# A change to a kernel

A Trainium2 kernel in Tile. Each change is traced through the code before it is run; then its result is given, and at the end why.

## The reference

~~~python
import numpy as np
import jax
import jax.numpy as jnp
def _softmax(x, axis=-1):
    return jax.nn.softmax(x, axis=axis)
def _gelu(x):
    return jax.nn.gelu(x, approximate=True)
def _silu(x):
    return jax.nn.silu(x)
def _sigmoid(x):
    return jax.nn.sigmoid(x)
def _layernorm(x, axis=-1, eps=1e-05):
    m = jnp.mean(x, axis=axis, keepdims=True)
    v = jnp.var(x, axis=axis, keepdims=True)
    return (x - m) / jnp.sqrt(v + eps)
def _scatter_add(tgt, idx, src, axis=0):
    return tgt.at[idx].add(src)
def _segment_sum(src, seg, n):
    return jax.ops.segment_sum(src, seg, n)
kernel_name = 'mk_adaln_ffn_d1_seqx_r4_50c2d7'
def setup_inputs(seed: int=0):
    np.random.seed(seed)
    _w = jnp.asarray
    def _rec_inputs():
        import jax
        import jax.numpy as jnp
        _rk = jax.random.key(seed)
        x = -1.394e-06 + 0.9999 * jax.random.normal(jax.random.fold_in(_rk, 1), (16, 256, 512), jnp.float32)
        _lenS = 256 - jax.random.randint(jax.random.fold_in(_rk, 7), (16,), 0, max(1, 256 // 4) + 1, jnp.int32)
        _lenS2 = 256 - jax.random.randint(jax.random.fold_in(_rk, 8), (16,), 0, max(1, 256 // 4) + 1, jnp.int32)
        cond_2048 = -0.00499425 + 1.0058 * jax.random.normal(jax.random.fold_in(_rk, 11), (16, 512), jnp.float32)
        return (x, cond_2048)
    x, cond_2048 = _rec_inputs()
    def _L0_cond_setup():
        import jax, jax.numpy as jnp
        import numpy as np
        B, T, D = (16, 128, 512)
        key = jax.random.key(seed)
        k0, k1, k2, k3 = jax.random.split(key, 4)
        scale = 1.0 / np.sqrt(D)
        return {'initial_state': jax.random.normal(k0, (B, D), jnp.float32), 'inputs': jax.random.normal(k1, (B, T, D), jnp.float32), 'W_ih': jax.random.normal(k2, (D, 3 * D), jnp.float32) * scale, 'W_hh': jax.random.normal(k3, (D, 3 * D), jnp.float32) * scale, 'b_ih': jnp.zeros((3 * D,), jnp.float32), 'b_hh': jnp.zeros((3 * D,), jnp.float32)}
    _L0_cond_all = _L0_cond_setup()
    _L0_cond_in = {k: v for k, v in _L0_cond_all.items() if k in ('W_ih', 'W_hh', 'b_ih', 'b_hh')}
    del _L0_cond_all
    def _L0_ffn_setup():
        import jax, jax.numpy as jnp
        import numpy as np
        NUM_EXPERTS = 16
        C = 1.0
        key = jax.random.key(seed)
        k1, k2, k3 = jax.random.split(key, 3)
        b, s, h = (4, 512, 512)
        return {'x': jax.random.normal(k1, (b, s, h), dtype=jnp.float32), 'router_w': jax.random.normal(k2, (h, NUM_EXPERTS), dtype=jnp.float32) * 0.02, 'router_b': jnp.zeros((NUM_EXPERTS,), dtype=jnp.float32), 'expert_w': jax.random.normal(k3, (h, h), dtype=jnp.float32) * 0.02, 'expert_b': jnp.zeros((h,), dtype=jnp.float32)}
    _L0_ffn_all = _L0_ffn_setup()
    _L0_ffn_in = {k: v for k, v in _L0_ffn_all.items() if k in ('router_w', 'router_b', 'expert_w', 'expert_b')}
    del _L0_ffn_all
    return {'x': x, 'cond_2048': cond_2048, 'L0_cond_W_ih': _L0_cond_in['W_ih'], 'L0_cond_W_hh': _L0_cond_in['W_hh'], 'L0_cond_b_ih': _L0_cond_in['b_ih'], 'L0_cond_b_hh': _L0_cond_in['b_hh'], 'L0_ffn_router_w': _L0_ffn_in['router_w'], 'L0_ffn_router_b': _L0_ffn_in['router_b'], 'L0_ffn_expert_w': _L0_ffn_in['expert_w'], 'L0_ffn_expert_b': _L0_ffn_in['expert_b']}
def reference(x, cond_2048, L0_cond_W_ih, L0_cond_W_hh, L0_cond_b_ih, L0_cond_b_hh, L0_ffn_router_w, L0_ffn_router_b, L0_ffn_expert_w, L0_ffn_expert_b):
    import jax
    import jax.numpy as jnp
    def _L0_cond_ref(initial_state, inputs, W_ih, W_hh, b_ih, b_hh):
        import jax, jax.numpy as jnp
        import numpy as np
        B, T, D = (16, 128, 512)
        def cell(h, x):
            gi = x @ W_ih + b_ih
            gh = h @ W_hh + b_hh
            i_r, i_z, i_n = jnp.split(gi, 3, axis=-1)
            h_r, h_z, h_n = jnp.split(gh, 3, axis=-1)
            r = jax.nn.sigmoid(i_r + h_r)
            z = jax.nn.sigmoid(i_z + h_z)
            n = jnp.tanh(i_n + r * h_n)
            h_new = (1.0 - z) * n + z * h
            return (h_new, h_new)
        xs = jnp.swapaxes(inputs, 0, 1)
        _, hs = jax.lax.scan(cell, initial_state, xs)
        return jnp.swapaxes(hs, 0, 1)
    def _L0_ffn_ref(x, router_w, router_b, expert_w, expert_b):
        import jax, jax.numpy as jnp
        import numpy as np
        NUM_EXPERTS = 16
        C = 1.0
        b, s, h = x.shape
        bs = b * s
        k = min(int(bs * C / NUM_EXPERTS), bs)
        xf = x.reshape(bs, h)
        logits = xf @ router_w + router_b
        S = jax.nn.softmax(logits, axis=-1)
        G, idx = jax.lax.top_k(S.T, k)
        tokens = xf[idx]
        out = jnp.einsum('ekh,hd->ekd', tokens, expert_w) + expert_b
        weighted = G[..., None] * out
        y = jnp.zeros((bs, h), dtype=x.dtype).at[idx.reshape(-1)].add(weighted.reshape(-1, h))
        return y.reshape(b, s, h)
    x = x + _L0_ffn_ref(_L0_cond_ref(cond_2048, x, L0_cond_W_ih, L0_cond_W_hh, L0_cond_b_ih, L0_cond_b_hh), L0_ffn_router_w, L0_ffn_router_b, L0_ffn_expert_w, L0_ffn_expert_b)
    return x
_drawn_inputs = setup_inputs
def setup_inputs(seed=0):
    import zlib
    import numpy as np
    out = dict(_drawn_inputs(seed))
    spreads = {'L0_cond_b_ih': (0.0, 0.8),
     'L0_cond_b_hh': (0.0, 0.8),
     'L0_ffn_router_b': (0.0, 0.8),
     'L0_ffn_expert_b': (0.0, 0.718)}
    factors = {'cond_2048': 8.0, 'L0_cond_W_hh': 4.561, 'L0_ffn_router_w': 3.627}
    for name, (base, spread) in spreads.items():
        noise = np.random.default_rng([zlib.crc32(name.encode()), seed]).standard_normal(out[name].shape)
        drawn = base * np.exp(spread * noise) if base else spread * noise
        out[name] = jnp.asarray(drawn.astype(out[name].dtype))
    for name, factor in factors.items():
        out[name] = (out[name] * factor).astype(out[name].dtype)
    return out
~~~

## The kernel

This version passes the check below. Parts that the changes do not touch are left out, as marked.

~~~python
from contextlib import ExitStack
import concourse.bass as bass
import concourse.tile as tile
from concourse import mybir
from concourse.masks import make_identity
from concourse._compat import with_exitstack
F32 = mybir.dt.float32
BF16 = mybir.dt.bfloat16
F16 = mybir.dt.float16
I32 = mybir.dt.int32
AF = mybir.ActivationFunctionType
ALU = mybir.AluOpType
AX = mybir.AxisListType
@with_exitstack
def kernel_body(
    ctx: ExitStack,
    tc: tile.TileContext,
    x: bass.AP,
    cond: bass.AP,
    w_ih: bass.AP,
    w_hh: bass.AP,
    b_ih: bass.AP,
# ... lines 23 to 28 left out
):
    nc = tc.nc
    B, T, D = x.shape
    E = router_w.shape[1]
    P = 128
    QD = 32
    KC = D // P
    TG = P // B
    NG = T // TG
    TOPK = min(B * T // E, B * T)
    const = ctx.enter_context(tc.tile_pool(name="const", bufs=1))
    xs = const.tile([P, NG, D], F32, name="xs")
    ht = const.tile([P, NG, KC, P], F32, name="ht")
    HD = D // 2
    ewr = const.tile([P, KC, E + D], F32, name="ewr")
    wih = const.tile([P, KC, 3, D], F32, name="wih")
    lg = const.tile([P, E, NG], F32, name="lg")
    eb = const.tile([P, D], F32, name="eb")
    tot = const.tile([P, NG], F32, name="tot")
    QG = NG * E // P
    GH = P // E
    NQ = T // 4
    N_EARLY = 10
    HEAD_FILL, PLACE = 2, 122
    ident = const.tile([P, P], F32, name="ident")
    same_f = const.tile([P, P], F32, name="same_f")
    same_h = const.tile([P, P], F16, name="same_h")
    row_of = const.tile([P, GH], F32, name="row_of")
    ones_b = const.tile([P, B], F32, name="ones_b")
    zero = xs[:, NG - 1, D - P // 2 :].bitcast(BF16)
    nc.gpsimd.memset(zero, 0.0)
    make_identity(nc, ident)
    def make_masks():
        nc.gpsimd.memset(ones_b, 1.0)
        shift = GH.bit_length() - 1
        at = xs[:, 10, 0:3].bitcast(I32)
        nc.gpsimd.iota(at[:, 0:1], pattern=[[0, 1]], base=0, channel_multiplier=1)
        nc.vector.tensor_single_scalar(at[:, 1:2], at[:, 0:1], shift, ALU.logical_shift_right)
        nc.vector.tensor_single_scalar(at[:, 2:3], at[:, 0:1], GH - 1, ALU.bitwise_and)
        at_f = xs[:, 11, 0:3]
        nc.vector.tensor_copy(at_f, at)
        to_i = xs[:, 11, P : 3 * P].bitcast(I32).rearrange("p (o e h) -> p o e h", o=2, h=GH)
        nc.gpsimd.iota(to_i[:, 0, :, :], pattern=[[1, E], [0, GH]], base=0, channel_multiplier=0)
        nc.gpsimd.iota(to_i[:, 1, :, :], pattern=[[0, E], [1, GH]], base=0, channel_multiplier=0)
        to = xs[:, 10, P : 3 * P].rearrange("p (o n) -> p o n", o=2)
        nc.vector.tensor_copy(to, to_i.rearrange("p o e h -> p o (e h)"))
        nc.vector.tensor_scalar(same_f, to[:, 0, :], at_f[:, 1:2], None, ALU.is_equal)
        nc.vector.tensor_copy(same_h, same_f)
        nc.vector.tensor_scalar(row_of, to[:, 1, 0:GH], at_f[:, 2:3], None, ALU.is_equal)
    def begin_sums(bank):
        n = bank.shape[-1]
        nc.tensor.matmul(
            bank, zero, zero[:, 0:E].unsqueeze(1).to_broadcast([P, n // E, E]), start=True, stop=True
        )
    early_groups = list(range(N_EARLY))
    late_groups = [g for g in range(NG) if g not in early_groups]
    AHEAD = 6
    RING = NG - 5
    LATE_X = N_EARLY + 6
    def wide(g):
        return ht[:, g, :, :].rearrange("p k d -> p (k d)")
    ps_m = ctx.enter_context(tc.tile_pool(name="ps_m", bufs=2, space=bass.MemoryType.PSUM))
    ps_x = ctx.enter_context(tc.tile_pool(name="ps_x", bufs=1, space=bass.MemoryType.PSUM))
    def late_part(g, pe, k, cols):
        for j in range(KC):
            q = slice(QD * j, QD * (j + 1))
            nc.tensor.matmul(
                pe[q, cols],
                ht[:, g, k, q],
                ewr[:, k, E:][:, cols],
                start=False,
                stop=(k == KC - 1),
                tile_position=(0, QD * j),
                skip_group_check=True,
            )
    whole, halves_d = slice(0, D), [slice(0, HD), slice(HD, D)]
    lo, hi = halves_d
    pairs = [(g, g + 1) for g in range(N_EARLY, NG - 4, 2)]
    pool_of = [(ps_x, "x0"), (ps_x, "x1"), (ps_m, "pe"), (ps_m, "pe")]
    gated = []
    def new_bank(i, which):
        pool, tag = pool_of[2 * (i % 2) + which]
        return pool.tile([P, D], F32, name=tag, tag=tag)
# ... lines 112 to 114 left out
    N_SETS = 3
    def set_of(ap):
        return [ap[:, HD * m : HD * (m + 1)].rearrange("p (k n) -> p k n", k=2) for m in range(4)]
    homes = [10, 12, 14, 2, 4]
    made = [set_of(xs[:, g : g + 2, :].rearrange("p g d -> p (g d)")) for g in homes]
    made += [set_of(room[:, 8 * HD + 4 * HD * i :]) for i in range(N_SETS)]
    parted = [room[:, 8 * HD + 4 * HD * N_SETS + HD * i :][:, 0:HD] for i in range(2)]
    parted.append(room[:, 11 * HD + 4 * HD * N_SETS :][:, 0:HD])
    eb_d = room[:, 10 * HD + 4 * HD * N_SETS :][:, 0:HD]
    def expert_block(h, cols):
        return ewr[:, 2 * h : 2 * h + 2, E:][:, :, cols]
    def mix(i):
        b11, b12, b21, b22 = (expert_block(h, cols) for h in range(2) for cols in (lo, hi))
        one, other = ((b12, b11), (b22, mixed[0]), (b22, b12), (b21, mixed[1]))[i]
        nc.vector.tensor_tensor(mixed[i], one, other, ALU.subtract)
    def state_block(g, h):
        return ht[:, g, 2 * h : 2 * h + 2, :]
    def make(i, m):
        g, g_ = pairs[i]
        a11, a12, a21, a22 = (state_block(at, h) for at in (g, g_) for h in range(2))
        s1, s2, s3, s4 = made[i]
        dst, one, other, op = (
            (s1, a21, a22, ALU.add),
            (s2, s1, a11, ALU.subtract),
            (s3, a11, a21, ALU.subtract),
            (s4, a12, s2, ALU.subtract),
        )[m]
        nc.vector.tensor_tensor(dst, one, other, op)
    banks_of = {}
    def bank_of(i, which):
        if (i, which) not in banks_of:
            banks_of[i, which] = new_bank(i, which)
        return banks_of[i, which]
    def region(i, name):
        which, half = {"a": (0, lo), "d": (0, lo), "e": (0, hi), "b": (1, lo), "c": (1, hi)}[name]
        return bank_of(i, which)[:, half]
    def preset_a(i):
        nc.scalar.copy(region(i, "a"), eb[:, lo])
    def preset_e(i):
        nc.scalar.copy(region(i, "e"), eb_d)
    def copy_of(i, dst, src):
        to = region(i, dst)
        nc.scalar.copy(to, region(i, src))
    ready = [g for g in early_groups if g not in range(2, 6)] + [2, 3, 4, 5]
    unsummed = []
    def drain(i, names):
        g, g_ = pairs[i]
        part = parted[i]
        for name in names:
            if name == "e":
                nc.scalar.copy(part, region(i, "e"))
                continue
            at, cols = {"a": (g, lo), "c": (g, hi), "d": (g_, lo), "b": (g_, hi)}[name]
            to = wide(at)[:, cols]
            if cols == lo or not gated:
                nc.scalar.copy(to, region(i, name))
                if cols == hi:
                    unsummed.append((at, part))
            else:
                nc.vector.tensor_tensor(to, region(i, name), part, ALU.add)
                ready.append(at)
    def add_part():
        at, part = unsummed.pop(0)
        nc.vector.tensor_tensor(wide(at)[:, hi], wide(at)[:, hi], part, ALU.add)
        ready.append(at)
    in_turn = (0, 1, 3, 2)
    while_x = [(i, m) for i in range(len(homes)) for m in in_turn]
    ahead = [(i, m) for i in range(len(homes), len(pairs)) for m in in_turn]
    def load_tokens(g):
        nc.sync.dma_start(out=xs[:, g, :], in_=x[:, g * TG : (g + 1) * TG, :])
    def extra():
        if ahead and not (unsummed and len(ahead) % 2):
            make(*ahead.pop(0))
        elif unsummed:
            add_part()
    last_sums = {}
    last_items = [(g, whole) for g in range(NG - 4, NG - 1)] + [(NG - 1, lo), (NG - 1, hi)]
    def end_of(i):
        drain(i, "db")
        if i + 2 < len(pairs):
            preset_a(i + 2)
            preset_e(i + 2)
        else:
            rest = last_items[2:4] if i + 2 == len(pairs) else last_items[4:]
            later.extend((lambda n=n: new_bank(i, n), item) for n, item in enumerate(rest))
    later = []
    def preset_last():
        bank, (g, cols) = later.pop(0)
        pe = bank()
        nc.scalar.copy(pe[:, cols], eb[:, cols])
        last_sums[g, cols.start] = pe
    def after(n, i):
        if n == 1:
            copy_of(i, "b", "a")
        elif n == 2:
            drain(i, "a")
        elif n == 3:
            drain(i, "c")
        elif n == 4:
            end_of(i)
        elif n == 5:
            drain(i, "e")
        elif n == 6:
            copy_of(i, "c", "b")
        else:
            copy_of(i, "d", "b")
            if i < len(homes):
                for g in range(homes[i], homes[i] + 2):
                    load_tokens(g)
    todo = []
    by_hand = [True]
    def catch_up():
        while todo:
            n, i = todo[0]
            del todo[0]
            after(n, i)
    def expert_product(n, i):
        g, g_ = pairs[i]
        s1, s2, s3, s4 = made[i]
        name, lhs, rhs = {
            1: ("a", state_block(g, 0), expert_block(0, lo)),
            2: ("a", state_block(g, 1), expert_block(1, lo)),
            3: ("c", s4, expert_block(1, hi)),
            4: ("d", state_block(g_, 1), mixed[3]),
            5: ("e", s1, mixed[0]),
            6: ("b", s2, mixed[1]),
            7: ("b", s3, mixed[2]),
        }[n]
        dst = region(i, name)
        for k in range(2):
            at = 0
            while at < HD:
                n_cols = HD - at if left[0] > 1 else min(P, HD - at)
                part = slice(at, at + n_cols)
                for j in range(KC):
                    q = slice(QD * j, QD * (j + 1))
                    nc.tensor.matmul(
                        dst[q, part],
                        lhs[:, k, q],
                        rhs[:, k, part],
                        start=False,
                        stop=(k == 1),
                        tile_position=(0, QD * j),
                        skip_group_check=True,
                    )
                at += n_cols
                left[0] -= n_cols // P
                if k == 1 and at == HD:
                    todo.append((n, i))
                    if not by_hand:
                        catch_up()
                yield
    def last_product(item, ks=range(KC)):
        g, cols = last_items[item]
        pe = last_sums[g, cols.start]
        for k in ks:
            late_part(g, pe, k, cols)
            if k == KC - 1:
                apply, send = gated
                apply(g, cols, pe[:, cols])
                send(g, cols)
            yield
    def late_parts():
        for n in (1, 5, 2, 6):
            yield from expert_product(n, 0)
        for i in range(len(pairs)):
            if i + 1 < len(pairs):
                for n, of in ((1, i + 1), (3, i), (7, i), (5, i + 1), (4, i), (2, i + 1), (6, i + 1)):
                    yield from expert_product(n, of)
            else:
                yield from last_product(0, range(0, 1))
                yield from expert_product(3, i)
                yield from expert_product(7, i)
                preset_last()
                yield from last_product(0, range(1, 2))
                yield from expert_product(4, i)
                preset_last()
        yield from last_product(0, range(2, KC))
        for item in range(1, len(last_items)):
            while later:
                preset_last()
            yield from last_product(item)
    parts = late_parts()
    left = [0]
    def expert_for(halves):
        left[0] += halves
        while left[0] > 0:
            next(parts)
    with (
        tc.tile_pool(name="wts", bufs=1) as wts,
        tc.tile_pool(name="xa", bufs=1) as xap,
        tc.tile_pool(name="xT", bufs=2) as xtp,
        tc.tile_pool(name="gates", bufs=1) as gp,
        tc.tile_pool(name="states", bufs=1) as sp,
        tc.tile_pool(name="ps_g", bufs=1, space=bass.MemoryType.PSUM) as ps_g,
    ):
        hs = sp.tile([P, KC, 2 * TG + 1, B], F32, name="hs")
        def slot(s):
            return 1 + (s - 1) % (2 * TG) if s else 0
        whh = wts.tile([P, KC, 3, D], F32, name="whh")
        bias = wts.tile([P, 4, P], F32, name="bias")
        ring = xs[:, RING:, :].rearrange("p g d -> p (g d)")[:, 0 : AHEAD * 3 * P].rearrange(
            "p (s g d) -> p s g d", g=3, d=P
        )
        W2 = 3 * D // 2
        C2 = 3 * P // 2
        spare = xs[:, RING:, :].rearrange("p g d -> p (g d)")[:, AHEAD * 3 * P : AHEAD * 3 * P + C2]
        t_flat = xs[:, RING - 9 : RING, :].rearrange("p g d -> p (g d)").rearrange(
            "p (t k n) -> p t k n", t=3, n=W2
        )
        t1, t2, nt4 = (t_flat[:, i] for i in range(3))
        sums = xs[:, RING - 10, :].rearrange("p (i m n) -> p i m n", i=4, m=2)
        rb = wts.tile([P, E], F32, name="rb")
        b_raw = xs[0:2, 3:6, :]
        b_n = xs[0:1, 6, :]
        c0 = xs[0:B, 7, :]
        ones = wts.tile([2, QD], F32, name="ones")
        nc.vector.memset(ones, 1.0)
        r_bank, n_bank, z_bank, l_bank = (ps_g.tile([P, D], F32, name=f"gates{i}") for i in range(4))
        x_bank0, x_bank1 = (ps_x.tile([P, D], F32, name=f"x{i}", tag=f"x{i}") for i in range(2))
# ... lines 335 to 337 left out
        def quadrant(j, m=QD):
            return slice(QD * j, QD * j + m)
        def columns(ap, j):
            return ap.rearrange("p (c j i) -> p j c i", j=KC, i=QD)[:, j]
        xT = {}
        def load_xa(g, xa, j, qs):
            for o in range(2):
                q = QD * j + B * o
                qs[o].dma_start(
                    out=xa[q : q + B],
                    in_=x[:, g * TG + o : (g + 1) * TG : 2, j * P : (j + 1) * P],
                )
        def load_x(g, j, s):
            cols = slice(j * P, (j + 1) * P)
            nc.gpsimd.tensor_copy(xs[0:1, g, cols][:, 0:1], hs[0:1, 0, slot(s), 0:1])
            nc.sync.dma_start(out=xs[:, g, cols], in_=x[:, g * TG : (g + 1) * TG, cols])
        def new_xa():
            return xap.tile([P, TG // 2, P], F32, name="xa")
        def turn_x(g, xa, pairs=slice(0, TG // 2)):
            if g not in xT:
                xT[g] = xtp.tile([P, TG // 2, P], F32, name="xt")
            nc.vector.transpose(
                xT[g][:, pairs, :].rearrange("p q (c r) -> p q c r", c=KC),
                xa[:, pairs, :].rearrange("p q (i c) -> p q c i", c=KC),
            )
        queues = (nc.sync, nc.scalar)
        ET = mybir.EngineType
        dummy = gp.tile([1, 1], F32, name="dummy")
        with tc.manual_schedule(engines={ET.SP, ET.Activation, ET.Pool}):
            def load_gate(gate, queue, ks=slice(0, KC)):
                queue.dma_start(
                    out=whh[:, ks, gate, :],
                    in_=w_hh[:, gate * D : (gate + 1) * D].rearrange("(c p) n -> p c n", c=KC)[:, ks, :],
                )
            def load_k(k, queue, cols):
                queue.dma_start(
                    out=wih[:, k].rearrange("p g d -> p (g d)")[:, cols],
                    in_=w_ih.rearrange("(p c) n -> p c n", c=KC)[:, k, cols],
                )
            half_k, third_k = 3 * D // 2, 2 * D
            nc.gpsimd.dma_start(out=c0, in_=cond)
            nc.sync.dma_start(out=xs[:, 0, :], in_=x[:, 0:TG, :])
            for k, at in enumerate((third_k, half_k, half_k, third_k)):
                load_k(k, nc.scalar, slice(0, at))
                if k == KC - 1:
                    nc.sync.dma_start(out=xs[:, 1, :], in_=x[:, TG : 2 * TG, :])
                load_k(k, nc.sync, slice(at, 3 * D))
            for gate in (0, 2, 1):
                for queue, ks in ((nc.scalar, slice(0, KC // 2)), (nc.sync, slice(KC // 2, KC))):
                    load_gate(gate, queue, ks)
            xa_next = new_xa()
            for c in range(KC):
                load_xa(2, xa_next, c, (nc.sync, nc.sync))
            nc.scalar.activation(dummy, ones[0:1, 0:1], AF.Sigmoid)
            for dst, src in (
# ... lines 393 to 395 left out
            ):
                nc.gpsimd.dma_start(out=dst, in_=src)
        def load_expert(part, s):
            first = (rb if part > KC else eb if part == KC else ewr[:, part])[0:1, 0:1]
            nc.gpsimd.tensor_copy(first, hs[0:1, 0, slot(s), 0:1])
            if part > KC:
                nc.sync.dma_start(out=rb, in_=router_b.rearrange("(o e) -> o e", o=1).to_broadcast([P, E]))
            elif part == KC:
                nc.sync.dma_start(out=eb, in_=expert_b.rearrange("(o d) -> o d", o=1).to_broadcast([P, D]))
            else:
                rows = slice(P * part, P * (part + 1))
                nc.sync.dma_start(out=ewr[:, part, 0:E], in_=router_w[rows, :])
                nc.sync.dma_start(out=ewr[:, part, E:], in_=expert_w[rows, :])
        def biases(bank):
            for i, rows in enumerate((b_raw[:, 0, :], b_raw[:, 1, :], b_raw[0:1, 2, :], b_n)):
                for j in range(KC):
                    nc.tensor.matmul(
                        bank[quadrant(j), P * i : P * (i + 1)],
                        ones[0 : rows.shape[0]],
                        columns(rows, j),
                        start=False,
                        stop=True,
                        tile_position=(0, QD * j),
                        skip_group_check=True,
                    )
        turned = gp.tile([P, P], F32, name="nT")
        def of_step(ap, odd):
            return ap.rearrange("p (c q b) -> p c q b", q=2, b=B)[:, :, odd, :]
        def gather(g, k):
            n = TG - 1 if g == NG - 1 else TG
            at = slot(g * TG + 1)
            nc.scalar.copy(
                ht[:, g, k, :].rearrange("p (b t) -> p b t", t=TG)[:, :, 0:n],
                hs[:, k, at : at + n, :].rearrange("p t b -> p b t"),
            )
        def logits(pl, ks, groups=range(KC), t=slice(0, TG)):
            by_t = lambda ap: ap.rearrange("p (b t) -> p b t", t=TG)[:, :, t]
            for k in ks:
                for g in groups:
                    q = quadrant(g % KC, E)
                    n = slice(0, P) if t == slice(0, TG) else None
                    nc.tensor.matmul(
                        pl[q, n] if n else by_t(pl[q]),
# ... lines 439 to 459 left out
        def less_max(h, pl):
            l = gp.tile([P, KC, QD], F32, name="l")
            nc.vector.transpose(l.rearrange("p c e -> p (c e)"), pl)
            nc.vector.tensor_tensor(
                l[:, :, 0:E], l[:, :, 0:E], rb.unsqueeze(1).to_broadcast([P, KC, E]), ALU.add
            )
            mx = gp.tile([P, KC], F32, name="mx")
            nc.vector.tensor_reduce(mx, l[:, :, 0:E], AX.X, ALU.max)
            nc.vector.tensor_tensor(
                lg[:, :, KC * h : KC * (h + 1)],
                l[:, :, 0:E].rearrange("p c e -> p e c"),
                mx.unsqueeze(1).to_broadcast([P, E, KC]),
                ALU.subtract,
            )
        def softmax(gs, stage):
            w = lg[:, :, gs]
            if stage == 0:
                nc.scalar.activation(w, w, AF.Exp)
            elif stage == 1:
                nc.vector.tensor_reduce(tot[:, gs], w.rearrange("p e g -> p g e"), AX.X, ALU.add)
            elif stage == 2:
                nc.vector.reciprocal(tot[:, gs], tot[:, gs])
            else:
                n = gs.stop - gs.start
                nc.vector.tensor_tensor(w, w, tot[:, gs].unsqueeze(1).to_broadcast([P, E, n]), ALU.mult)
        pes = {}
        def expert_begin(g):
            pes[g] = ps_m.tile([P, D], F32, name="pe", tag="pe")
            nc.scalar.copy(pes[g], eb)
        def expert(g, k, cols):
            for j in range(KC):
                nc.tensor.matmul(
                    pes[g][quadrant(j), cols],
                    ht[:, g, k, quadrant(j)],
                    ewr[:, k, E:][:, cols],
                    start=False,
                    stop=(k == KC - 1),
                    tile_position=(0, QD * j),
                    skip_group_check=True,
                )
        def expert_done(g, half):
            d = slice(HD * half, HD * (half + 1))
            nc.vector.tensor_copy(wide(g)[:, d], pes[g][:, d])
        def preset_first(p):
            nc.scalar.copy(rr[p % 2], ring[:, p % AHEAD, 0, :])
        def preset_rest(p):
            nc.scalar.copy(hn[p % 2], bias[:, 3, :])
            if p % (KC * TG // 2) == TG + 1:
                nc.scalar.copy(
                    lgt.rearrange("p (c e) -> p c e", e=QD),
                    zero.rearrange("p (c e) -> p c e", c=KC),
                )
            nc.scalar.copy(zz[p % 2], ring[:, p % AHEAD, 1, :])
        def x_part(p, k, bank, gates=slice(0, 3), start=True):
            g, pair = divmod(p, TG // 2)
            lhs = xT[g][:, pair, QD * k : QD * (k + 1)]
            at = slice(P * gates.start, P * gates.stop)
            for j in range(KC):
                nc.tensor.matmul(
                    bank[quadrant(j), at],
                    lhs,
                    columns(wih[:, k, gates, :].rearrange("p g d -> p (g d)"), j),
                    start=start and k == 0,
                    stop=(k == KC - 1),
                    tile_position=(0, QD * j),
                    skip_group_check=True,
                )
        def x_done(p, bank):
            nc.vector.tensor_tensor(
                ring[:, p % AHEAD, :, :], bank[:, 0 : 3 * P].rearrange("p (g d) -> p g d", d=P), bias[:, 0:3, :], ALU.add
            )
# ... lines 531 to 535 left out
        e_sum = l_bank[:, P : P + C2]
        def mixes(part, ks=slice(0, 2)):
            half = lambda h, cols: wih[:, 2 * h : 2 * h + 2].rearrange("p k g d -> p k (g d)")[:, :, cols]
            (b11, b12), (b21, b22) = ([half(h, cols) for cols in (low, high)] for h in range(2))
            dst, one, other = ((t1, b12, b11), (t2, b22, t1), (b12, b22, b12), (nt4, b21, t2))[part]
            nc.vector.tensor_tensor(dst[:, ks], one[:, ks], other[:, ks], ALU.subtract)
        def x_sums(g):
            of = xT[g].rearrange("p (m o) d -> p m o d", o=2)
            a11, a12, a21, a22 = (of[:, :, o, P // 2 * h : P // 2 * (h + 1)] for o in range(2) for h in range(2))
            s1, s2, s3, s4 = (sums[:, i] for i in range(4))
            nc.vector.tensor_tensor(s1, a21, a22, ALU.add)
            nc.vector.tensor_tensor(s2, s1, a11, ALU.subtract)
            nc.vector.tensor_tensor(s3, a11, a21, ALU.subtract)
            nc.vector.tensor_tensor(s4, a12, s2, ALU.subtract)
        def x_of(quad, o, h):
            g, m = divmod(quad, 2)
            return xT[g][:, 2 * m + o, P // 2 * h : P // 2 * (h + 1)]
        def x_product(i, quad, parts=((0, C2),)):
            s_of = lambda n: sums[:, n - 1, quad % 2]
            at = lambda h, cols: [flat(2 * h + k)[:, cols] for k in range(2)]
            of = lambda t: [t[:, k] for k in range(2)]
            dst, lhs, rows = {
                1: lambda: (a_sum, x_of(quad, 0, 0), at(0, low)),
                2: lambda: (a_sum, x_of(quad, 0, 1), at(1, low)),
                3: lambda: (c_sum, s_of(4), at(1, high)),
                4: lambda: (d_sum, x_of(quad, 1, 1), of(nt4)),
                5: lambda: (e_sum, s_of(1), of(t1)),
                6: lambda: (b_sum, s_of(2), of(t2)),
                7: lambda: (b_sum, s_of(3), at(0, high)),
            }[i]()
            for k in range(2):
                for at, to in parts:
                    for j in range(KC):
                        nc.tensor.matmul(
                            dst[quadrant(j), at:to],
                            lhs[:, QD * k : QD * (k + 1)],
                            columns(rows[k], j)[:, at // QD : to // QD],
                            start=False,
                            stop=(k == 1),
                            tile_position=(0, QD * j),
                            skip_group_check=True,
                        )
        def ring_of(quad, o, at=0):
            return ring[:, (2 * quad + o) % AHEAD].rearrange("p g d -> p (g d)")[:, at : at + C2]
        def x_rest(quad):
            one, two = (ring_of(quad, o, C2) for o in range(2))
            nc.vector.tensor_tensor(two, b_sum, one, ALU.add)
            nc.vector.tensor_tensor(one, c_sum, one, ALU.add)
        def h_part(s, gate, ks):
            p, odd = divmod(s, 2)
            m = QD if odd else B
            dst, gate_ = {"r": (rr[p % 2], 0), "z": (zz[p % 2], 1), "n": (hn[p % 2], 2)}[gate]
            for k in ks:
                lhs = hs[:, k, slot(s) - odd : slot(s) + 1, :].rearrange("p t b -> p (t b)")
                for j in range(KC):
                    nc.tensor.matmul(
                        dst[quadrant(j, m)],
                        lhs,
                        columns(whh[:, k, gate_, :], j),
                        start=False,
                        stop=(k == KC - 1),
                        tile_position=(0, QD * j),
                        skip_group_check=True,
                    )
        idles = [ps_m.tile([P, D], F32, name="idle", tag="pe") for _ in range(2)]
        def keep_clock(n, banks=idles):
            for i in range(n):
                begin_sums(banks[i % len(banks)])
        with tc.manual_schedule(engines={ET.PE, ET.Activation, ET.DVE, ET.Pool}):
            make_masks()
            for bank in banks:
                begin_sums(bank)
            keep_clock(8)
            held = (r_bank, n_bank, z_bank, x_bank0, x_bank1, idles[1])
            def spread_x(g, bank):
                xT[g] = xtp.tile([P, TG // 2, P], F32, name="xt")
                for c in range(KC):
                    nc.tensor.transpose(bank[:, P * c : P * (c + 1)], xs[:, g, c::KC], ident)
                for q in range(TG // 2):
                    to = xT[g][:, q, :].rearrange("p (c o b) -> p c o b", c=KC, b=B)
                    nc.vector.tensor_copy(
                        to, bank.rearrange("p (c b t) -> p c t b", c=KC, t=TG)[:, :, 2 * q : 2 * q + 2, :]
                    )
            spread_x(0, idles[0])
            keep_clock(2, (idles[1],))
            for k in range(KC):
                for p in range(KC):
                    x_part(p, k, held[p], start=False)
                if k == 1:
                    mixes(0)
                    for c in range(KC):
                        nc.tensor.transpose(
                            idles[0][:, B * c : B * (c + 1)], c0[:, P * c : P * (c + 1)], ident[0:B, 0:B]
                        )
                    nc.vector.tensor_copy(
                        hs[:, :, 0, :], idles[0][:, 0 : KC * B].rearrange("p (k b) -> p k b", b=B)
                    )
                elif k == 2:
                    biases(l_bank)
                    nc.vector.tensor_copy(bias, l_bank.rearrange("p (g d) -> p g d", d=P))
# ... lines 636 to 640 left out
            for p in range(KC):
                x_done(p, held[p])
                if p == 0:
                    preset_first(0)
                elif p == 2:
                    preset_rest(0)
            for p in (KC, KC + 1):
                for k in range(KC):
                    for gates in (slice(0, 1), slice(1, 3)):
                        x_part(p, k, held[p], gates, start=False)
                if p == KC:
                    mixes(3)
                x_done(p, held[p])
                if p == KC:
                    nc.scalar.copy(a_sum, bias_f[:, 0:C2])
            keep_clock(HEAD_FILL, (idles[0],))
        first, second = range(KC // 2), range(KC // 2, KC)
        with tc.manual_schedule(engines={ET.PE, ET.Activation, ET.DVE, ET.Pool, ET.SP}):
            seen = gp.tile([1, 8], F32, name="seen")
# ... lines 660 to 664 left out
            for s in range(T):
# ... lines 666 to 672 left out
                r = gp.tile([P, P], F32, name=f"r{odd}")
                nc.scalar.activation(r, rr[p % 2], AF.Sigmoid)
                if not odd and p < T // 2 - 1:
                    preset_first(p + 1)
                nc.vector.tensor_copy(seen[0:1, s % 8 : s % 8 + 1], r[0:1, 0:1])
# ... lines 678 to 719 left out
                t, nT, zT = (
                    [gp.tile([P, P // 2], F32, name=f"{name}{half}") for half in range(2)]
                    for name in (f"t{odd}", "nT", "zT")
                )
                u, v = (
                    [gp.tile([P, KC // 2, B], F32, name=f"{name}{half}") for half in range(2)]
                    for name in ("u", "v")
                )
                zs = [gp.tile([P, P // 2], F32, name=f"zs{odd}{half}") for half in range(2)]
# ... lines 729 to 765 left out
                def turn_n(half):
                    nc.vector.transpose(nT[half], t[half])
                def turn_z(half, part=slice(0, P // 2)):
                    nc.vector.transpose(zT[half][:, part], zs[half][:, part])
                def less_n(half):
                    nc.vector.tensor_tensor(
                        u[half], hs[:, halves[half][2], slot(s), :], of_step(nT[half], odd), ALU.subtract
                    )
                def by_z(half):
                    nc.vector.tensor_tensor(v[half], u[half], of_step(zT[half], odd), ALU.mult)
                def plus_n(half):
                    nc.vector.tensor_tensor(
                        hs[:, halves[half][2], slot(s + 1), :], v[half], of_step(nT[half], odd), ALU.add
                    )
# ... lines 780 to 792 left out
                if apart and c == 6:
                    less_max(g // KC - 1, lgt)
                if done and s > 6 * TG and (c in (0, 5, 6) or quad >= NQ):
                    for g_, half in done[: 1 + (quad >= NQ)]:
                        expert_done(g_, half)
                        copied += half
                    del done[: 1 + (quad >= NQ)]
                elif s > (N_EARLY + 11) * TG and while_x and c in (0, 5, 6):
                    make(*while_x.pop(0))
                if s < 2:
                    mixes(2, slice(s, s + 1))
# ... lines 804 to 810 left out
                elif g + 3 < NG:
                    if c == KC:
                        xa_next = new_xa()
                    nc.gpsimd.tensor_copy(xa_next[quadrant(c - KC), 0, 0:1], hs[quadrant(c - KC), 0, slot(s), 0:1])
                    load_xa(g + 3, xa_next, c - KC, (nc.sync, nc.sync))
                if s > T - TG:
                    for g_ in range(LATE_X + 2 * (c - 1), min(RING, LATE_X + 2 * c)):
                        nc.gpsimd.tensor_copy(xs[0:1, g_, 0:1], hs[0:1, 0, slot(s), 0:1])
                        nc.sync.dma_start(out=xs[:, g_, :], in_=x[:, g_ * TG : (g_ + 1) * TG, :])
                if 0 < s < KC + 3:
                    load_expert(s - 1, s)
                if s == T - 2:
                    for k in range(KC):
                        gather(NG - 1, k)
                if s == T - 12:
                    nc.vector.tensor_tensor(eb_d, eb[:, hi], eb[:, lo], ALU.subtract)
                if T - 12 <= s < T - 8:
                    mix(s - (T - 12))
                if s >= T - TG:
                    make(*ahead.pop(0))
                if s == T - TG:
                    preset_a(0)
                    preset_e(0)
                elif s > T - TG:
                    catch_up()
                if s == T - 5:
                    preset_a(1)
                    preset_e(1)
            assert not (blocks or done or while_x)
            last_logits(lgt)
            nc.vector.tensor_copy(
                ht[:, NG - 1, :, :].rearrange("p k (b t) -> p k b t", t=TG)[:, :, :, TG - 1], hs[:, :, slot(T), :]
            )
            for g in range(RING, NG):
                load_tokens(g)
            catch_up()
            expert_for(7)
            old, new = slice(0, NG - KC), slice(NG - KC, NG)
            softmax(old, 0)
            less_max(NG // KC - 1, lgt)
            softmax(old, 1)
            catch_up()
            softmax(new, 0)
            softmax(old, 2)
            softmax(new, 1)
            softmax(new, 2)
            softmax(old, 3)
            softmax(new, 3)
            extra()
            extra()
            by_hand.clear()
            expert_for(12)
    with (
        tc.tile_pool(name="route", bufs=1) as rt,
        tc.tile_pool(name="work", bufs=2) as wk,
        tc.tile_pool(name="ps_s", bufs=1, space=bass.MemoryType.PSUM) as ps_s,
        tc.tile_pool(name="ps_n", bufs=1, space=bass.MemoryType.PSUM) as ps_n,
        tc.tile_pool(name="ps_e", bufs=2, space=bass.MemoryType.PSUM) as ps_e,
    ):
        sT = rt.tile([P, QG * P], F32, name="sT")
        ge = rt.tile([P, QG * P], BF16, name="ge")
        at_least = rt.tile([P, QG * P], F32, name="at_least")
        made.append(set_of(rt.tile([P, 4 * HD], F32, name="made")))
        parted += [rt.tile([P, HD], F32, name=f"part{i}") for i in range(len(pairs) - 3)]
        by_row = lambda ap: ap.rearrange("p (q b t) -> p b q t", q=QG, b=B)
        by_step = lambda ap: ap.rearrange("p b (q t) -> p b q t", q=QG)
        def count(at, name):
            cnt = wk.tile([P, 1], F16, name=name)
            with nc.allow_low_precision("whole numbers up to a row's length, exact in float16"):
                nc.vector.tensor_scalar(
                    ge, sT, at.bitcast(F32), None, ALU.is_ge, ALU.add, accum_out=cnt
                )
            return cnt
        def by_bits(known, high, low, counts, meanwhile):
            below = (1 << low) - 1
            cand = wk.tile([P, 1], I32, name="cand")
            nc.vector.memset(cand, known | 1 << high)
            for bit in range(high, low - 1, -1):
# ... lines 889 to 894 left out
                off = wk.tile([P, 1], I32, name="off")
                nc.vector.tensor_scalar(off, n, float(TOPK), float(1 << bit), ALU.is_lt, ALU.mult)
                nxt = wk.tile([P, 1], I32, name="cand")
                if bit == low and not below:
                    nc.vector.tensor_tensor(nxt, cand, off, ALU.bitwise_xor)
                else:
                    nc.vector.scalar_tensor_tensor(
                        nxt, cand, 1 << (bit - 1) if bit > low else below, off,
                        ALU.bitwise_or, ALU.bitwise_xor,
                    )
                cand = nxt
            return cand
        def above(counts):
            n = counts.shape[-1]
            too_few = rt.tile([P, n], F32, name="too_few")
            nc.vector.tensor_copy(too_few, counts)
            nc.vector.scalar_tensor_tensor(too_few, too_few, float(TOPK), too_few, ALU.is_lt, ALU.mult)
            room = rt.tile([P, 1], F32, name="room")
            nc.vector.tensor_reduce(room, too_few, AX.X, ALU.max)
            nc.vector.tensor_scalar(room, room, -1.0, float(TOPK), ALU.mult, ALU.add)
            return room
        def sum_weights(q, pg):
            nc.tensor.matmul(pg[:, q, :], at_least[:, q * P : (q + 1) * P], row_of, start=True, stop=True)
        def gate_of(pg):
            gate = rt.tile([P, NG], F32, name="gate")
            nc.vector.tensor_copy(
                gate.rearrange("p (h q) -> p h q", q=QG), pg.rearrange("p q h -> p h q")
            )
            return gate
        def add_gated(g, cols, ap):
            nc.vector.scalar_tensor_tensor(
                xs[:, g, cols], ap, gate[:, g : g + 1], xs[:, g, cols], ALU.mult, ALU.add
            )
        def send(g, cols):
            nc.sync.dma_start(out=out[:, g * TG : (g + 1) * TG, cols], in_=xs[:, g, cols])
        def store(g, sums):
            add_gated(g, whole, sums)
            send(g, whole)
        HIGH, LOW, KNOWN = 27, 13, 3 << 28
        NTOP, CHECK = 8, 36
        flag = rt.tile([1, 1], I32, name="flag")
        order = rt.tile([P, NTOP], F32, name="order")
        for i in range(NTOP):
            nc.gpsimd.memset(order[:, i : i + 1], float(i + 1))
        with tc.manual_schedule(engines={ET.PE, ET.Activation, ET.DVE}):
            bank = ps_s.tile([P, D], F32, name="bank", tag="s")
# ... lines 941 to 943 left out
            ps_last = ps_n.tile([P, P], F32, name="ps_last", tag="n")
# ... lines 945 to 954 left out
            def meanwhile(bit):
                extra()
                expert_for(7)
            top = by_bits(KNOWN, HIGH, LOW, counts, meanwhile)
            nc.vector.scalar_tensor_tensor(at_least, sT, top.bitcast(F32), sT, ALU.is_le, ALU.mult)
            most = rt.tile([P, NTOP], F32, name="most")
            nc.vector.max(out=most, in_=at_least)
            spread = rt.tile([P, GH, NTOP], F32, name="spread")
# ... lines 963 to 969 left out
            all_most = ps_n.tile([P, GH * NTOP], F32, name="all_most", tag="n")
# ... lines 971 to 974 left out
            kth = rt.tile([P, 1], F32, name="kth")
# ... lines 976 to 986 left out
            later.extend((lambda: ps_e.tile([P, D], F32, name="pe", tag="pe"), item) for item in last_items[:2])
# ... lines 988 to 991 left out
            for n, _ in enumerate(parts):
# ... lines 993 to 1001 left out
                elif n == CHECK + 5:
                    n_at = ps_n.tile([P, 1], F32, name="n", tag="n")
                    nc.tensor.matmul(n_at, same_h, cnt, start=True, stop=True)
                    wrong = wk.tile([P, 1], F16, name="wrong")
                    nc.vector.tensor_scalar(wrong, n_at, float(TOPK), None, ALU.not_equal)
                elif n == CHECK + 10:
                    n_wrong = ps_n.tile([1, 1], F32, name="n_wrong", tag="n")
# ... lines 1009 to 1012 left out
        with tc.If(again > 0):
            before_f = rt.tile([P, P], F32, name="before_f")
            of_row = rt.tile([P, 1], F32, name="of_row")
            steps = rt.tile([P, GH], F32, name="steps")
# ... lines 1017 to 1024 left out
            keep = rt.tile([P, B, QG * TG], F32, name="keep")
# ... lines 1026 to 1031 left out
            eq = rt.tile([P, B, QG * TG], F32, name="eq")
            nc.vector.tensor_scalar(by_step(eq), by_row(sT), kth, None, ALU.is_equal)
            rank = rt.tile([P, B, QG * TG], F32, name="rank")
# ... lines 1035 to 1042 left out
            row = rt.tile([P, B], F32, name="row")
            nc.vector.tensor_scalar(row, rank[:, :, QG * TG - 1], -1.0, None, ALU.mult)
            upto = rt.tile([P, B], F32, name="upto")
            nc.vector.tensor_tensor_scan(upto, ones_b, row, 0.0, ALU.mult, ALU.add)
            nc.vector.tensor_tensor(upto, upto, row, ALU.subtract)
            n_first = ps_n.tile([P, B], F32, name="n_first", tag="n")
# ... lines 1049 to 1052 left out
            last = rt.tile([P, B], F32, name="last")
# ... lines 1054 to 1063 left out
            for g in range(NG):
                sums = wide(g)
                if g >= NG - 4:
                    sums = ps_e.tile([P, D], F32, name="pe", tag="pe")
# ... lines 1068 to 1071 left out
_INS = [
# ... lines 1073 to 1075 left out
_OUTS = [((16, 256, 512), "float32")]
def kernel(**inputs):
# ... lines 1078 to 1084 left out
    for name in _INS:
        a = _np.ascontiguousarray(inputs[name])
        arrays[f"in_{name}_dram"] = a
        args.append(nc.dram_tensor(f"in_{name}_dram", a.shape, _mybir.dt.from_np(a.dtype), kind="ExternalInput").ap())
    for i, (shape, dtype) in enumerate(_OUTS):
        dt = _mybir.dt.from_np(_np.dtype(dtype))
        args.append(nc.dram_tensor(f"out_{i}_dram", shape, dt, kind="ExternalOutput").ap())
# ... lines 1092 to 1097 left out
~~~

## The check

Each version is built for the chip and then run in the instruction-level simulator with its race detector on. The run must end, and the outputs must be finite and agree with the reference within bounds. A version can fail by a data race, a semaphore race, a deadlock, NaN or inf, wrong values, a read of memory that it has not written, or a refusal by the build. The simulator fills memory that was never written with NaN and refuses most reads of bytes that still belong to an earlier tile. Tile gives a tile its slot at its first write; tiles of one tag take their slots in the order in which the code first writes them, while other ready work may be reordered; a deadlock over slots is found when the kernel is built.

## Change 1, to the kernel above

~~~diff
--- before.py
+++ after.py
@@ -49,7 +49,7 @@
     GH = P // E
     NQ = T // 4
     N_EARLY = 10
-    HEAD_FILL, PLACE = 2, 122
+    HEAD_FILL, PLACE = 1, 122
     ident = const.tile([P, P], F32, name="ident")
     same_f = const.tile([P, P], F32, name="same_f")
     same_h = const.tile([P, P], F16, name="same_h")
@@ -165,14 +165,9 @@
                 nc.scalar.copy(part, region(i, "e"))
                 continue
             at, cols = {"a": (g, lo), "c": (g, hi), "d": (g_, lo), "b": (g_, hi)}[name]
-            to = wide(at)[:, cols]
-            if cols == lo or not gated:
-                nc.scalar.copy(to, region(i, name))
-                if cols == hi:
-                    unsummed.append((at, part))
-            else:
-                nc.vector.tensor_tensor(to, region(i, name), part, ALU.add)
-                ready.append(at)
+            nc.scalar.copy(wide(at)[:, cols], region(i, name))
+            if cols == hi:
+                unsummed.append((at, part))
     def add_part():
         at, part = unsummed.pop(0)
         nc.vector.tensor_tensor(wide(at)[:, hi], wide(at)[:, hi], part, ALU.add)
@@ -192,12 +187,18 @@
     def end_of(i):
         drain(i, "db")
         if i + 2 < len(pairs):
-            preset_a(i + 2)
-            preset_e(i + 2)
+            unset.append(i + 2)
+            if i == 0:
+                preset_pair()
         else:
             rest = last_items[2:4] if i + 2 == len(pairs) else last_items[4:]
             later.extend((lambda n=n: new_bank(i, n), item) for n, item in enumerate(rest))
     later = []
+    unset = []
+    def preset_pair():
+        i = unset.pop(0)
+        preset_a(i)
+        preset_e(i)
     def preset_last():
         bank, (g, cols) = later.pop(0)
         pe = bank()
@@ -216,6 +217,8 @@
             drain(i, "e")
         elif n == 6:
             copy_of(i, "c", "b")
+            if unset:
+                preset_pair()
         else:
             copy_of(i, "d", "b")
             if i < len(homes):
@@ -275,20 +278,16 @@
                 send(g, cols)
             yield
     def late_parts():
-        for n in (1, 5, 2, 6):
-            yield from expert_product(n, 0)
-        for i in range(len(pairs)):
-            if i + 1 < len(pairs):
-                for n, of in ((1, i + 1), (3, i), (7, i), (5, i + 1), (4, i), (2, i + 1), (6, i + 1)):
-                    yield from expert_product(n, of)
-            else:
-                yield from last_product(0, range(0, 1))
-                yield from expert_product(3, i)
-                yield from expert_product(7, i)
-                preset_last()
-                yield from last_product(0, range(1, 2))
-                yield from expert_product(4, i)
-                preset_last()
+        begin = (1, 0), (1, 1), (6, 0), (5, 0), (6, 1), (5, 1), (3, 0), (2, 0), (7, 0), (3, 1), (4, 0), (2, 1), (7, 1)
+        for n, i in begin:
+            yield from expert_product(n, i)
+        for i in range(2, len(pairs)):
+            for n, of in ((1, i), (4, i - 1), (6, i), (5, i), (3, i), (2, i), (7, i)):
+                yield from expert_product(n, of)
+        while later:
+            preset_last()
+        yield from last_product(0, range(0, 2))
+        yield from expert_product(4, i)
         yield from last_product(0, range(2, KC))
         for item in range(1, len(last_items)):
             while later:
@@ -376,8 +375,11 @@
                 )
             half_k, third_k = 3 * D // 2, 2 * D
             nc.gpsimd.dma_start(out=c0, in_=cond)
-            nc.sync.dma_start(out=xs[:, 0, :], in_=x[:, 0:TG, :])
-            for k, at in enumerate((third_k, half_k, half_k, third_k)):
+            for queue, h in ((nc.scalar, 0), (nc.sync, 1)):
+                queue.dma_start(
+                    out=xs[P // 2 * h : P // 2 * (h + 1), 0, :], in_=x[B // 2 * h : B // 2 * (h + 1), 0:TG, :]
+                )
+            for k, at in enumerate((half_k, half_k, half_k, third_k)):
                 load_k(k, nc.scalar, slice(0, at))
                 if k == KC - 1:
                     nc.sync.dma_start(out=xs[:, 1, :], in_=x[:, TG : 2 * TG, :])
@@ -605,7 +607,7 @@
             make_masks()
             for bank in banks:
                 begin_sums(bank)
-            keep_clock(8)
+            keep_clock(2)
             held = (r_bank, n_bank, z_bank, x_bank0, x_bank1, idles[1])
             def spread_x(g, bank):
                 xT[g] = xtp.tile([P, TG // 2, P], F32, name="xt")
@@ -620,7 +622,8 @@
             keep_clock(2, (idles[1],))
             for k in range(KC):
                 for p in range(KC):
-                    x_part(p, k, held[p], start=False)
+                    for gates in (slice(0, 1), slice(1, 3)) if p == k == 0 else (slice(0, 3),):
+                        x_part(p, k, held[p], gates, start=False)
                 if k == 1:
                     mixes(0)
                     for c in range(KC):
@@ -833,7 +836,7 @@
                     preset_e(0)
                 elif s > T - TG:
                     catch_up()
-                if s == T - 5:
+                if s == T - 7:
                     preset_a(1)
                     preset_e(1)
             assert not (blocks or done or while_x)
@@ -844,12 +847,13 @@
             for g in range(RING, NG):
                 load_tokens(g)
             catch_up()
+            by_hand.clear()
             expert_for(7)
             old, new = slice(0, NG - KC), slice(NG - KC, NG)
             softmax(old, 0)
             less_max(NG // KC - 1, lgt)
             softmax(old, 1)
-            catch_up()
+            expert_for(3)
             softmax(new, 0)
             softmax(old, 2)
             softmax(new, 1)
@@ -858,8 +862,7 @@
             softmax(new, 3)
             extra()
             extra()
-            by_hand.clear()
-            expert_for(12)
+            expert_for(9)
     with (
         tc.tile_pool(name="route", bufs=1) as rt,
         tc.tile_pool(name="work", bufs=2) as wk,
~~~

### Trace

1. The diff, hunk by hunk.
- `HEAD_FILL` goes from 2 to 1: one fewer filler matmul in `keep_clock(HEAD_FILL, ...)`.
- `drain`: every region goes out through `nc.scalar.copy`, and hi halves always go to `unsummed`.
- `end_of`, `unset`, `preset_pair`: the presets of pair i+2 (tags x0 and pe) are deferred, except for i == 0.
- `after`, n == 6: pops `unset`.
- `late_parts`: new product order and new `preset_last` placement.
- Head loads: `xs[:, 0, :]` is split by partition over two queues, and the column cut of `wih` k=0 moves.
- `keep_clock(8)` becomes 2, and `x_part` for p = k = 0 is split by gate.
- The preset of pair 1 moves from s = T-5 to T-7.
- `by_hand.clear()` moves earlier; `expert_for` 7+12 becomes 7+3+9.

2. Sizes: T=256, B=16, P=128, TG=8, NG=32, KC=4, D=512, HD=256. `pairs` is (10,11) to (26,27), 9 entries, i = 0..8.

3. Head loads. h=0 writes partitions 0..63 from batches 0..7, and h=1 writes 64..127 from batches 8..15. A partition is b*8+t, as in the single DMA, so all 128 are written. For k=0 the scalar queue writes columns 0..767 and sync writes 768..1535, which is complete. The consumers are ordered by semaphores that Tile generates.

4. Filler and the split `x_part`. `begin_sums(bank)` still runs over `banks`. `keep_clock(2)` visits idles[0] and idles[1] once each, so `held[5]`, which is idles[1], still gets its `start=True` zeroing. The gate slices (0,1) and (1,3) cover columns 0..127 and 128..383 with `start=False`, so each column gets exactly one k=0 term. Correct. `HEAD_FILL` at 1 only drops a filler on idles[0].

5. `unset` by hand. end_of(0) appends 2 and pops it at once. (4,1) appends 3, and after(6,2) pops it before (1,3). (4,2) appends 4, popped at (6,3). (4,6) appends 8, popped at (6,7) before (1,8). (4,7) takes the else branch and puts items 2 and 3 in `later`. At (6,0), (6,1) and (6,8) the list is empty and `if unset` guards the pop. No preset is missed.

6. Bank reuse. Pair 2 takes x0 and x1 from pair 0. By end_of(0), products 5, 3 and 2 of pair 0 have run and e, c, a, d and b are drained, so pair 0 no longer needs either bank. Pair 3 takes the two "pe" slots after end_of(1). The banks close.

7. The preset of pair 1 at T-7. (1,1) is now the second product, 4 units in. Would it be issued before its preset? The in-loop `expert_for` amounts are in lines left out. The printed lines do not decide this.

8. Accumulation order per pair for PSUM. b is copied from a after 1, and 6 adds to b. c is copied from b after 6, and 3 adds to c. 7 adds to b, then d is copied from b after 2 has been drained from a. In `begin`, pair 0 has 1, 6, 5, 3, 2, 7, 4: every PSUM copy sits before its consumer. The loop has 1, 6, 5, 3, 2, 7, then 4 in the next trip. The regions are right on the PSUM side.

9. The drains also write SBUF. Do they overwrite an operand still needed? `drain` writes `wide(at)[:, cols]`, and `wide(g)` is `ht[:, g, :, :].rearrange("p k d -> p (k d)")`. Columns `hi` are 256..511, which is k = 2 and 3. `state_block(g, h)` is `ht[:, g, 2 * h : 2 * h + 2, :]`, so `state_block(g, 1)` is exactly those bytes.
- a goes to (g, lo), which is A11. Its readers are product 1 and the `make` sums, both before product 2. Closes.
- d and b go to g_ lo and hi. b's half holds A22, whose reader is product 4, and both drains follow 4. Closes.
- c goes to (g, hi), which is A12. Its readers are s4 (already made) and product 2: `2: ("a", state_block(g, 1), expert_block(1, lo))`. So drain c must follow product 2.

10. The removed order ran `for n in (1, 5, 2, 6)` for pair 0 and put (2, i+1) before the next trip's (3, i+1), so 2 always preceded 3. The new loop is `(1, i), (4, i - 1), (6, i), (5, i), (3, i), (2, i), (7, i)`, so 3 comes directly before 2.

11. Middle trip, i = 4, g = 18. `by_hand` is empty, so when k == 1 and at == HD in product 3 `catch_up()` runs `after(3, 4)` inside the generator, before its yield. That calls `drain(4, "c")`, which emits `nc.scalar.copy(wide(18)[:, hi], region(4, "c"))`. Only then does `expert_product(2, 4)` emit matmuls with `lhs = ht[:, 18, 2:4, :]`. Tile sees a read after a write and makes the matmuls wait for the copy. They read the partial output block U2+P3 instead of the states A12. Nothing is unordered, so there is no race, and the data is finite and written.

12. First trip, pair 0. (2,0) directly follows (3,0) as well. If `catch_up` came only by hand, some matmuls of 2 might be issued before the drain; that is uncertain. Pair 1 has (4,0) between (3,1) and (2,1). Last trip, i = 8, g = 26: same as the middle one. Pairs 2..8 are affected on every schedule, since they cannot be reached before `by_hand.clear()`: the preset of pair 2 waits for (4,0), the eleventh product.

13. Size of the effect. Region a ends as P1 + bias + (wrong operand)·B21. It is drained to `wide(g)[:, lo]` and multiplied by the gate into `xs`. The true operand is a GRU state of order one, while the replacement is an expert output that even has (token, feature) layout instead of (feature, token). The error is comparable with the whole K-half contribution, for at least seven groups of 128 tokens over 256 columns. Rounding bounds would not absorb that wherever the gate is non-zero.

14. `unsummed` after gating. Does anything call `add_part` there? The route loop's body is mostly left out, so that stays open.

15. The tail. `while later: preset_last()` comes after (7,8), so items 2 and 3 from end_of(7) are preset, and item 0 has its bank before `last_product(0, range(0, 2))`. (4,8) then supplies item 4, which is preset inside the item loop. `load_tokens(homes[i])` follows product 7, after 3, 5 and 6 have read `made[i]`. Both close.

16. Weighing. The certain fault is the drain of c over `state_block(g, 1)` before product 2 reads it, for pairs 2 to 8, on any schedule. The build has no reason to object, and the values are finite and ordered. The open points (the T-7 preset and the `unsummed` flush) are only possible faults. The forecast is a completed run whose output differs from the reference.

Verdict before the run: it gives wrong values (chance of passing: 4 in 100).

### Result

The version gave wrong values.

~~~text
output 0 (16, 256, 512): relative error 2.142e-01 (under 2e-2 is asked for); farthest at (0, 182, 253): -3.8912465572357178 for 1.6807135343551636
~~~

## Trying a fix

Step 11 found this fault. The message's farthest element, (0, 182, 253), is time 182, hence group 22, the first of pair 6, at column 253 of `lo`: the region `a` half that product 2 fills. A repair must place every product 2 before its product 3.

~~~diff
--- before.py
+++ after.py
@@ -279,9 +279,9 @@
             yield
     def late_parts():
-        begin = (1, 0), (1, 1), (6, 0), (5, 0), (6, 1), (5, 1), (3, 0), (2, 0), (7, 0), (3, 1), (4, 0), (2, 1), (7, 1)
+        begin = (1, 0), (1, 1), (6, 0), (5, 0), (6, 1), (5, 1), (2, 0), (3, 0), (7, 0), (2, 1), (4, 0), (3, 1), (7, 1)
         for n, i in begin:
             yield from expert_product(n, i)
         for i in range(2, len(pairs)):
-            for n, of in ((1, i), (4, i - 1), (6, i), (5, i), (3, i), (2, i), (7, i)):
+            for n, of in ((1, i), (4, i - 1), (6, i), (5, i), (2, i), (3, i), (7, i)):
                 yield from expert_product(n, of)
         while later:
~~~

Every product 2 now reads the states before the drain of `c` replaces them, for pairs 0 and 1 as well. Products 1 and 6 still precede both, and 7 follows both, so the copies between regions keep their order. The drain of `a` comes one product earlier, so the fourth sum of `make` must be ready by then, which is likely. The early preset of pair 1 and the flush of `unsummed` rest on left-out lines. Chance of passing: 88 in 100.

The patched version passed the check.

The pass confirms that the two changed lines cure the fault in the simulator; the patched version was not run on a chip. Nothing in the change is given up but its placing of product 3 before product 2, and neither line was run alone. "A repair must place every product 2 before its product 3" is too strict: holding back the drain of `c` until product 2 had read the states would also keep the read before the overwrite. "The drain of `a` comes one product earlier" is false for pair 1, where (2, 1) moves from twelfth to tenth. The fourth sum that matters to that drain is `s3`, the last in `in_turn`, which reads `a11`; `s4` reads `a12`, which the drain of `a` does not touch. The forecast's "likely" about `make` guessed at left-out lines; the pass bears it out for this run.

## Why change 1 failed

The rule is to consume before overwriting in place, and it follows from the code: Tile keeps the order in which the code emits the copy and the matmuls, here a read after a write. Before the change region c also went out over A12, by a copy or, once `gated` was set, by an add of the part, but (2, i+1) came a trip before (3, i+1). A chip executing the failing order would compute with the same wrong operand; not run.

The trace in hindsight. The forecast was right. Steps 10 and 11 decided it, with what step 9 says of the drain of `c`, and the trace's counts hold: 9 pairs, (4,0) eleventh, 7 groups for pairs 2 to 8. Step 9's "both before product 2" is not forced by the product order: `s3` reads `a11`, but its only reader is product 7, which follows product 2, and part of the calls that make the sums lies in left-out lines. Step 9 also leaves out that `s1` reads A22. Step 12's "they cannot be reached before `by_hand.clear()`" rests on in-loop `expert_for` amounts that are left out, so "every schedule" was not closed. The T-7 preset of step 7 and the queueing into `unsummed` of step 14 are kept by the patched version, and its pass settles both for the simulator.

To carry over. When products are reordered in a kernel that drains results in place over their operands, list for each drain the last reader of the bytes it overwrites and check that reader still comes first; Tile's dependencies faithfully preserve a wrong order.
